# A change to a kernel

A Trainium2 kernel in Tile. Each change is traced through the code before it is run; then its result is given, and at the end why.

## The inputs

From the reference program:

~~~python
kernel_name = 'mk_conv_preact_d2_conv_nchw48_42d280'
~~~

The reference program's inputs, by name, type and shape:

~~~text
x: float32 [1, 48, 256, 256]
L0_conv_w_qkv: float32 [144, 48]
L0_conv_w_dw: float32 [144, 1, 3, 3]
L0_conv_temperature: float32 [8, 1, 1]
L0_conv_w_proj: float32 [48, 48]
L1_conv_Ws: float32 [3, 64, 64]
L1_conv_Hs: float32 [3, 64, 64]
L1_conv_Cs: float32 [3, 48, 48]
~~~

## The kernel

This version passes the check below. Parts that the changes do not touch are left out, as marked.

~~~python
from contextlib import ExitStack
import concourse.bass as bass
import concourse.tile as tile
from concourse import mybir
from concourse._compat import with_exitstack
from concourse.masks import make_identity
F32 = mybir.dt.float32
F32R = mybir.dt.float32r
AF = mybir.ActivationFunctionType
ALU = mybir.AluOpType
AX = mybir.AxisListType
PSUM = bass.MemoryType.PSUM
DRAM = bass.MemoryType.DRAM
C = 48
H = W = 256
HALF = H // 2
P2 = 2 * C
KS = 4
KK = KS * KS
NH = 8
HD = C * KK // NH
NT = (H // KS) * (W // KS)
NBORDER = (H // KS + 2) * (W // KS + 2) - NT
EPS = 1e-5
TMAX = 60.0
CH = 7
CR = 9
HC = 3 * C // NH
NP1 = CH * HC
PX = W // KS
# ... lines 31 to 33 left out
GROUPS = [(0, H0), (H0, NH)]
NOT = 3
TP = 256
T3 = 3
WS = 64
# ... lines 39 to 54 left out
):
    nc = tc.nc
    xc = x.rearrange("b c y x -> (b c) y x")
    oc = out.rearrange("b c y x -> (b c) y x")
    const = ctx.enter_context(tc.tile_pool(name="const", bufs=1))
    dram = ctx.enter_context(tc.tile_pool(name="dram", bufs=1, space=DRAM))
    TR = 2 * CR * KS + (CH - 1) * CR * KS
    CN = CR * PX
    t1 = [dram.tile([(h1 - h0) * HC, TR, W + 2], F32, name=f"t1_{h0}") for h0, h1 in GROUPS]
    qkv = [dram.tile([3, CH, HC * KK, CN + PX], F32, name=f"qkv{h}") for h in range(NH)]
    os_ = dram.tile([NT // TP, C * KK, TP], F32, name="os_")
    x1s = dram.tile([C, H, W], F32, name="x1s")
    ident = const.tile([128, 128], F32, name="ident")
    make_identity(nc, ident)
    ones = const.tile([C, 128], F32, name="ones")
    nc.vector.memset(ones, 1.0)
    gm = const.tile([P2, P2], F32, name="gm")
    nc.scalar.dma_start(out=gm, in_=gmat)
    wq = const.tile([P2, 2 * M0], F32, name="wq")
    nc.vector.memset(wq, 0.0)
    wr = const.tile([64 + C, M1], F32, name="wr")
    wp = const.tile([P2, P2], F32, name="wp")
    nc.vector.memset(wp, 0.0)
    for s in range(2):
        r = slice(s * C, (s + 1) * C)
        for h in range(NH if s == 0 else H0):
            o = s * M0 + h * HC if h < H0 else (h - H0) * HC
            nc.scalar.dma_start(
                out=(wq[r] if h < H0 else wr[0:C])[:, o : o + HC].rearrange("c (z e) -> c z e", z=3),
                in_=w_qkvT.rearrange("c (z h e) -> h c z e", z=3, h=NH)[h],
            )
        nc.scalar.dma_start(out=wp[r, r], in_=w_projT)
    dwt = const.tile([NP1, NH, 9], F32, name="dwt")
    dws = w_dw.rearrange("(z h e) i a b -> z e h (i a b)", z=3, h=NH)
    for z in range(3):
        for j in range(CH):
            p = j * HC + z * 6
            nc.sync.dma_start(out=dwt[p : p + 6], in_=dws[z])
    tb = const.tile([1, NH], F32, name="tb")
    nc.scalar.dma_start(out=tb, in_=temp.rearrange("h a b -> (a b) h"))
    tabs = const.tile([1, 2], F32, name="tabs")
    nc.vector.tensor_reduce(tabs[:, 0:1], tb, AX.X, ALU.max)
    nc.vector.tensor_reduce(tabs[:, 1:2], tb, AX.X, ALU.min, negate=True)
    tlarge = const.tile([1, 1], F32, name="tlarge")
    nc.vector.tensor_reduce(tlarge, tabs, AX.X, ALU.max)
    large = const.tile([1, 1], mybir.dt.int32, name="large")
    nc.vector.tensor_single_scalar(large, tlarge, TMAX, ALU.is_gt)
    nmx = const.tile([128, NH * NT // 128], F32, name="nmx")
    nc.vector.memset(nmx, 0.0)
    mean0 = const.tile([P2, 1], F32, name="mean0")
    rstd0 = const.tile([P2, 1], F32, name="rstd0")
    mean1 = const.tile([P2, 1], F32, name="mean1")
    rstd1 = const.tile([P2, 1], F32, name="rstd1")
    bias = const.tile([128, 2], F32, name="bias")
    same = const.tile([NP1, NP1], F32, name="same")
    nmul = const.tile([NP1, NH], F32, name="nmul")
    nadd = const.tile([NP1, 1], F32, name="nadd")
    def group_stats(st, mean, rstd, pool, pspool):
        mv = pool.tile([P2, 2], F32, name="mv")
        nc.vector.bn_aggr(mv, st.rearrange("p n s -> p (n s)"))
        pm = pspool.tile([P2, 1], F32, name="pm", tag="pstat")
        nc.tensor.matmul(pm, lhsT=gm, rhs=mv[:, 0:1], start=True, stop=True)
        nc.vector.tensor_copy(mean, pm)
        d = pool.tile([P2, 1], F32, name="gsd")
        nc.vector.tensor_sub(d, mv[:, 0:1], mean)
        e = pool.tile([P2, 1], F32, name="gse")
        nc.vector.scalar_tensor_tensor(e, d, d, mv[:, 1:2], ALU.mult, ALU.add)
        pv = pspool.tile([P2, 1], F32, name="pv", tag="pstat")
        nc.tensor.matmul(pv, lhsT=gm, rhs=e, start=True, stop=True)
        f = pool.tile([P2, 1], F32, name="gsf")
        nc.vector.tensor_scalar_add(f, pv, EPS)
        g = pool.tile([P2, 1], F32, name="gsg")
        nc.scalar.activation(g, f, AF.Sqrt)
        nc.vector.reciprocal(rstd, g)
        return mv, e
    def pointwise(ps, dst, xs, on_vector=False):
        nc.tensor.matmul(ps[: 2 * M0], lhsT=wq, rhs=xs.rearrange("p a b -> p (a b)"), start=True, stop=True)
        src = ps[: 2 * M0].rearrange("p (a b) -> p a b", a=2)
        dst = dst[:, :, 1 : W + 1]
        if on_vector:
            nc.vector.tensor_scalar_add(dst, src, bias[: 2 * M0, 0:1])
        else:
            nc.scalar.activation(dst, src, AF.Identity, bias=bias[: 2 * M0, 0:1])
    def both_halves(t, y, n, base=0):
        return [t[:, base + s * HALF + y : base + s * HALF + y + n, :] for s in range(2)]
    class Strip:
        def __init__(self, j):
            self.j = j
        def load(self):
            self.xs = cv.tile([64 + C, 2, W], F32, name="xs", bufs=3)
            for s, rows in enumerate(both_halves(xc, 2 * self.j, 2)):
                nc.sync.dma_start(out=self.xs[s * 64 : s * 64 + C], in_=rows)
        def run(self, ps):
            self.ot = ots[self.j % len(ots)]
            for s in range(2):
# ... lines 150 to 159 left out
        def store(self):
            for s, rows in enumerate(both_halves(t1[1], 2 * self.j, 2, base=1)):
                nc.sync.dma_start(out=rows, in_=self.ot[:, 2 * s : 2 * s + 2, :])
    class Depthwise:
        def __init__(self, h, r, pool=None):
            self.h, self.r = h, r
            self.pool, self.bufs = (pool, 4) if pool else (cv, 1)
        def load(self, engs=None):
            g = [i for i, (h0, h1) in enumerate(GROUPS) if h0 <= self.h < h1][0]
            c0 = (self.h - GROUPS[g][0]) * HC
            self.pad = self.pool.tile([NP1, KS + 2, W + 2], F32, name="pad", bufs=2 * self.bufs)
            rows = t1[g][c0 : c0 + HC, self.r * KS : self.r * KS + CH * CR * KS, :]
            rows = rows.rearrange("c (j y) x -> j c y x", j=CH)[:, :, : KS + 2, :]
            if engs:
                for j in range(CH):
                    engs[j % len(engs)].dma_start(out=self.pad[j * HC : (j + 1) * HC], in_=rows[j])
            else:
                nc.sync.dma_start(out=self.pad, in_=rows)
        def first(self):
            self.acc = self.pool.tile([NP1, KS, W], F32, name="acc", bufs=2)
            nc.scalar.mul(self.acc, self.pad[:, 0:KS, 0:W], dwt[:, self.h, 0:1])
        def taps_on_tensor(self, diag, ps):
            for i in range(2):
                for tap in range(9):
# ... lines 184 to 193 left out
        def tap(self, tap):
            dy, dx = divmod(tap, 3)
            nc.vector.scalar_tensor_tensor(
                self.acc,
                self.pad[:, dy : dy + KS, dx : dx + W],
                dwt[:, self.h, tap : tap + 1],
                self.acc,
                ALU.mult,
                ALU.add,
            )
        def square(self):
            self.sq = self.pool.tile([NP1, KS, W], F32, name="sq", tag="t4" if self.bufs == 1 else "sq", bufs=self.bufs)
            nc.scalar.activation(self.sq, self.acc, AF.Square)
        def reduce(self):
            self.ss = self.pool.tile([NP1, PX], F32, name="ss", bufs=self.bufs)
            nc.vector.tensor_reduce(self.ss, self.sq.rearrange("p a (x b) -> p x a b", b=KS), AX.XY, ALU.add)
        def norm(self):
            self.pn = one.tile([NP1, PX], F32, name="pn", tag="one")
            nc.tensor.matmul(self.pn, lhsT=same, rhs=self.ss, start=True, stop=True)
        def root(self, on_scalar=False):
            n = self.pool.tile([NP1, PX], F32, name="n", bufs=2)
            nc.vector.tensor_scalar_max(n, self.pn, 1e-24)
            y = self.pool.tile([NP1, PX], F32, name="y", bufs=2)
# ... lines 217 to 225 left out
            z = self.pool.tile([NP1, PX], F32, name="z", bufs=self.bufs)
# ... lines 227 to 232 left out
        def scale(self):
            self.o = self.pool.tile([NP1, KK, PX], F32, name="o", bufs=self.bufs)
            nc.vector.tensor_tensor(
                self.o.rearrange("p (a b) x -> p a b x", a=KS),
                self.acc.rearrange("p a (x b) -> p a b x", b=KS),
                self.y.rearrange("p (u v x) -> p u v x", u=1, v=1).to_broadcast([NP1, KS, KS, PX]),
                ALU.mult,
            )
        def high(self):
            self.oh = self.pool.tile([NP1, KK, PX], F32R, name="oh", bufs=self.bufs)
            nc.scalar.copy(self.oh, self.o)
        def low(self, eng=nc.vector):
            self.ol = self.pool.tile([NP1, KK, PX], F32R, name="ol", tag="t4", bufs=self.bufs)
            eng.tensor_sub(self.ol, self.o, self.oh.bitcast(F32))
        def store(self, parts=(0, 1, 2), eng=nc.gpsimd):
            px = slice(self.r * PX, (self.r + 1) * PX)
            for i in parts:
                eng.dma_start(
                    out=qkv[self.h][i].rearrange("j (c k) n -> (j c) k n", k=KK)[:, :, px],
                    in_=self.o if i == 2 else (self.ol if i else self.oh).bitcast(F32),
                )
    NB = NT // 128
    G = 2
    NM = NT // 512
    def load(to, src, n0, n1, eng=nc.sync):
        n = n0
        while n < n1:
            j = min(n // CN, CH - 1)
            m = min(n1, (j + 1) * CN if j < CH - 1 else NT)
            eng.dma_start(out=to[:, n - n0 : m - n0], in_=src[j, :, n - j * CN : m - j * CN])
            n = m
    def load_keys(kt, h, m, eng=nc.sync):
        col = m * 512, (m + 1) * 512
        k0, k1 = (qkv[h][i, :, HD : 2 * HD] for i in range(2))
        to = kt.bitcast(F32)
        load(to[0:HD, 0, :], k0, *col, eng)
        load(to[HD:128, 0, :], k1[:, 0:32], *col, eng)
        load(to[0:64, 1, :], k1[:, 32:], *col, eng)
        load(to[64:128, 1, :], k1[:, 32:], *col, eng)
    def load_queries(qt, h, g):
        col = g * 256, (g + 1) * 256
        to = qt.bitcast(F32)
        for i in range(2):
            qi = qkv[h][i, :, 0:HD]
            load(to[0:HD, i, :], qi, *col)
            load(to[HD:128, i, :], qi[:, 0:32], *col)
            load(to[i * 64 : (i + 1) * 64, 2, :], qi[:, 32:], *col)
    def logits(ps, qt, kts, q0, j):
        for i in range(2):
            for r in range(3):
                nc.tensor.matmul(
                    ps[:, i, :],
                    lhsT=qt[:, r, q0 : q0 + 128],
                    rhs=kts[2 * j + i][:, r // 2, :],
                    start=(r == 0),
                    stop=(r == 2),
                )
    def depthwise_all(h):
        rows = [Depthwise(h, r) for r in range(CR + 1)]
        rows[0].load()
        for i, d in enumerate(rows):
            if i < CR:
                rows[i + 1].load()
            d.first()
            for t in range(1, 9):
                d.tap(t)
            for f in (d.square, d.reduce, d.norm, d.root, d.scale, d.high, d.low, d.store):
                f()
    def depthwise_first():
        with tc.tile_pool(name="dg", bufs=1) as dg, tc.tile_pool(name="dps", bufs=3, space=PSUM) as dps:
            diag = dg.tile([NP1, 9, NP1], F32, name="diag")
# ... lines 304 to 307 left out
            def taps(r):
                if r in on_tensor:
                    rows[r].taps_on_tensor(diag, dps.tile([NP1, 2, 512], F32, name="dps"))
                else:
                    rows[r].first()
                    for t in range(1, 9):
                        rows[r].tap(t)
# ... lines 315 to 338 left out
    with tc.tile_pool(name="xn", bufs=1) as xnp, tc.tile_pool(name="cst", bufs=1) as cst, tc.tile_pool(
        name="nps", bufs=2, space=PSUM
    ) as nps, tc.tile_pool(name="pw", bufs=4, space=PSUM) as pw:
        zr = cst.tile([128, W + 2], F32, name="zr")
        nc.gpsimd.memset(zr, 0.0)
        for (h0, h1), t in zip(GROUPS, t1):
            for y in (0, H + 1):
                nc.gpsimd.dma_start(out=t[:, y, :], in_=zr[: (h1 - h0) * HC])
        xr = xnp.tile([P2, HALF, W], F32, name="xr")
        parts = [16] * 7 + [8, 4, 4]
        st0 = cst.tile([P2, HALF * W // 512, 6], F32, name="st0")
        for i, LR in enumerate(parts):
            j = sum(parts[:i])
            for s in range(2):
                eng = nc.sync if s == 0 else nc.scalar
                eng.dma_start(
                    out=xr[s * C : (s + 1) * C, j : j + LR, :], in_=xc[:, s * HALF + j : s * HALF + j + LR, :]
                )
            for i in range(0, LR, 2):
                nc.vector.bn_stats(st0[:, (j + i) // 2, :], xr[:, j + i : j + i + 2, :].rearrange("p a b -> p (a b)"))
        group_stats(st0, mean0, rstd0, cst, nps)
        nc.vector.tensor_scalar_mul(wq, wq, rstd0)
        nc.vector.tensor_scalar_mul(wr[0:C], wr[0:C], rstd0[0:C])
        nc.gpsimd.dma_start(out=wr[64 : 64 + C], in_=wr[0:C])
        for g, (w, k) in enumerate(((wq, P2), (wr, C))):
            m = w.shape[1]
            pb = nps.tile([128, 1], F32, name="pb0", tag="pstat")
            nc.tensor.matmul(pb[:m], lhsT=w[:k], rhs=mean0[:k], start=True, stop=True)
            nc.vector.tensor_scalar_mul(bias[:m, g : g + 1], pb[:m], -1.0)
        pick = cst.tile([2 * CH, NP1], F32, name="pick")
# ... lines 369 to 375 left out
        pk = nps.tile([NP1, NP1], F32, name="pk", bufs=1)
        nc.tensor.matmul(pk, lhsT=pick, rhs=pick, start=True, stop=True)
        nc.vector.tensor_copy(same, pk)
        row = cst.tile([1, NH + 1, NP1], F32, name="row")
        rv = row.rearrange("u i (j z c) -> u i j z c", j=CH, z=3)
# ... lines 381 to 387 left out
        pr = nps.tile([NP1, NH + 1], F32, name="pr", bufs=1)
        for i in range(NH + 1):
            nc.tensor.matmul(pr[:, i : i + 1], lhsT=row[:, i, :], rhs=ones[0:1, 0:1], start=True, stop=True)
        nc.vector.tensor_copy(nmul, pr[:, :NH])
        nc.vector.tensor_copy(nadd, pr[:, NH : NH + 1])
        OR = 8
        for y in range(0, HALF, OR):
            ot = xnp.tile([2 * M0, OR, W + 2], F32, name="ot0", bufs=4)
            nc.gpsimd.memset(ot[:, :, 0:1], 0.0)
            nc.gpsimd.memset(ot[:, :, W + 1 : W + 2], 0.0)
            for i in range(0, OR, 2):
                ps = pw.tile([128, 512], F32, name="pw")
                pointwise(ps, ot[:, i : i + 2, :], xr[:, y + i : y + i + 2, :], on_vector=(i // 2 % 2 == 1))
            for s, rows in enumerate(both_halves(t1[0], y, OR, base=1)):
                nc.sync.dma_start(out=rows, in_=ot[s * M0 : (s + 1) * M0])
    attention = ExitStack()
    cv = attention.enter_context(tc.tile_pool(name="cv", bufs=1))
    one = attention.enter_context(tc.tile_pool(name="one", bufs=2, space=PSUM))
    ots = [cv.tile([M1, 4, W + 2], F32, name=f"ot{i}") for i in range(NOT)]
    for t in ots:
        nc.gpsimd.memset(t[:, :, 0:1], 0.0)
        nc.gpsimd.memset(t[:, :, W + 1 : W + 2], 0.0)
    depthwise_first()
    with tc.If(nc.values_load(large) > 0):
        with tc.tile_pool(name="sps", bufs=2, space=PSUM) as sps:
            for j in range(HALF // 2):
                w = Strip(j)
                w.load()
                w.run(sps.tile([128, 2, 512], F32, name="sps"))
# ... lines 417 to 419 left out
        with tc.tile_pool(name="mk", bufs=NM) as mk, tc.tile_pool(name="mq", bufs=2) as mq, tc.tile_pool(
            name="mps", bufs=2, space=PSUM
        ) as mps:
            for h in range(NH):
                kts = []
                for m in range(NM):
                    kt = mk.tile([128, 2, 512], F32R, name="mkt")
                    load_keys(kt, h, m)
                    kts.append(kt)
                for nb in range(NB):
                    if nb % 2 == 0:
                        qt = mq.tile([128, 3, 256], F32R, name="mqt")
                        load_queries(qt, h, nb // 2)
                    mx = mq.tile([128, 4], F32, name="mx")
                    for j in range(4):
                        ps = mps.tile([128, 2, 512], F32, name="mps")
                        logits(ps, qt, kts, nb % 2 * 128, j)
                        cut = mq.tile([128, 1024], F32, name="cut")
# ... lines 438 to 442 left out
    with tc.tile_pool(name="ahead", bufs=2) as ah, tc.tile_pool(name="ae", bufs=3) as ae, tc.tile_pool(
        name="asm", bufs=6
    ) as asm, tc.tile_pool(name="ao", bufs=1) as ao, tc.tile_pool(name="big", bufs=3, space=PSUM) as big:
        MB = 8
        NK = NB // MB
        NG = NB // G
        keys, queries, values, oaccs = {}, {}, {}, {}
        def load_key(h, m, eng=nc.sync):
            keys[h, m] = ah.tile([128, 2, 512], F32R, name="kt", bufs=14)
            load_keys(keys[h, m], h, m, eng)
        def load_query(h, g):
            queries[h, g] = ah.tile([128, 3, 256], F32R, name="qt", bufs=2)
            load_queries(queries[h, g], h, g)
        def load_value(h, m):
            vt = ah.tile([HD, 4 * 128], F32, name="vt")
            load(vt, qkv[h][2, :, 2 * HD :], m * 512, (m + 1) * 512)
            values[h, m] = vt
        def turn(h, m):
            ps = one.tile([128, 4, HD], F32, name="pst", tag="one")
            for i in range(4):
                nc.tensor.transpose(ps[:, i, :], values[h, m][:, i * 128 : (i + 1) * 128], ident[:HD, :HD])
            vT = ah.tile([128, 4, HD], F32, name="vT", bufs=9)
            nc.scalar.copy(vT, ps)
            values[h, m] = vT
        e0 = ao.tile([128, NH * NB], F32, name="e0")
        nc.scalar.activation(e0, nmx, AF.Exp)
        def scores(h, nb):
            b = h * NB + nb
            e = ae.tile([128, NT], F32, name="e")
            zs = asm.tile([128, 4], F32, name="zs")
            kts = [keys[h, m] for m in range(NM)]
            for j in range(4):
                ps = big.tile([128, 2, 512], F32, name="big")
# ... lines 476 to 484 left out
        def normalised(h, nb, e, zs):
            b = h * NB + nb
            zt = asm.tile([128, 1], F32, name="zt")
            nc.vector.tensor_reduce(zt, zs, AX.X, ALU.add)
            zu = asm.tile([128, 1], F32, name="zu")
            nc.vector.scalar_tensor_tensor(zu, e0[:, b : b + 1], float(NBORDER), zt, ALU.mult, ALU.add)
            rz = asm.tile([128, 1], F32, name="rz")
            nc.vector.reciprocal(rz, zu)
            vn = asm.tile([128, HD], F32, name="vn")
            nc.vector.tensor_scalar_mul(vn, values[h, nb // 4][:, nb % 4, :], rz)
            return e, vn
        def weigh(h, g, blocks, k):
            ps = big.tile([128, 2, 512], F32, name="big")
# ... lines 498 to 508 left out
            if g == 0:
                oaccs[h, k] = ao.tile([128, 2, 4 * HD], F32, name="oacc", bufs=5)
                nc.vector.tensor_copy(oaccs[h, k], ps[:, :, : 4 * HD])
            else:
                nc.vector.tensor_add(oaccs[h, k], ps[:, :, : 4 * HD], oaccs[h, k])
        def store(h, m):
            pt = one.tile([HD, 4, 128], F32, name="pt", tag="one")
            for i in range(4):
                nc.tensor.transpose(pt[:, i, :], oaccs[h, m // 2][:, m % 2, i * HD : (i + 1) * HD], ident)
            oo = asm.tile([HD, 512], F32, name="oo", bufs=2)
            nc.scalar.copy(oo, pt.rearrange("p i n -> p (i n)"))
            for i in range(512 // TP):
                nc.gpsimd.dma_start(
                    out=os_[m * (512 // TP) + i, h * HD : (h + 1) * HD, :], in_=oo[:, i * TP : (i + 1) * TP]
                )
        load_query(0, 0)
        for m in range(NM):
            load_key(0, m, (nc.scalar, nc.sync, nc.gpsimd)[m % 3])
        for m in range(2):
            load_value(0, m)
            turn(0, m)
        strips = [[Strip(s)] if s < HALF // 2 else [] for s in range(NH * NG * NK + 2)]
        for s in range(2):
            for w in strips[s]:
                w.load()
        with tc.manual_schedule():
            load_query(0, 1)
            block = scores(0, 0)
            for h in range(NH):
                more = h + 1 < NH
                rows = {r: Depthwise(h + 1, r) for r in range(CR + 1)} if more else {}
                for g in range(NG):
                    p, d, n = rows.get(g - 2), rows.get(g - 1), rows.get(g)
                    if h == 0 and 0 < g <= 6:
                        load_value(0, g + 1)
                    if more and CR + 2 <= g < CR + 6:
                        for m in range(2):
                            load_value(h + 1, (g - CR - 2) * 2 + m)
                    if more and CR + 3 <= g < CR + 6:
                        for m in range(2):
                            load_key(h + 1, (g - CR - 3) * 2 + m)
                    blocks = [normalised(*block)]
                    block = scores(h, g * G + 1)
                    if more and g == NG - 1:
                        load_key(h + 1, 6)
                        load_key(h + 1, 7, nc.gpsimd)
                    if g + 2 < NG:
                        load_query(h, g + 2)
                    elif more:
# ... lines 558 to 580 left out
                    for k in range(NK):
# ... lines 582 to 588 left out
                        for w in strips[s]:
                            w.run(big.tile([128, 2, 512], F32, name="big"))
# ... lines 591 to 597 left out
                        if k == 2 and g + 1 in rows:
                            rows[g + 1].load()
                        if k == 3 and d:
                            d.scale()
                        if h == 0 and 0 < g <= 6 and k == 0:
                            turn(0, g + 1)
                        if more and CR + 2 <= g < CR + 6 and k in (0, 2):
                            turn(h + 1, (g - CR - 2) * 2 + k // 2)
                        if g == 0 and h > 0 and k == 0:
                            for m in range(6, 8):
                                store(h - 1, m)
                        if g == NG - 1 and k > 0:
                            for m in range(2 * k - 2, 2 * k):
                                store(h, m)
            for m in range(6, 8):
                store(NH - 1, m)
    attention.close()
    l1c = ctx.enter_context(tc.tile_pool(name="l1c", bufs=1))
    RP = TP // PX * KS
    NP = TP
    with tc.tile_pool(name="pj", bufs=3) as pj, tc.tile_pool(name="pjs", bufs=1) as pjs, tc.tile_pool(
        name="pps", bufs=3, space=PSUM
    ) as pps, tc.tile_pool(name="pp1", bufs=1, space=PSUM) as pp1:
        st1 = pjs.tile([P2, HALF * W // 512, 6], F32, name="st1")
        ov = os_.rearrange("t (c k) n -> t c k n", k=KK)
        for t in range(HALF // RP):
            ot = pj.tile([P2, KK, NP], F32, name="pot")
            xt = pj.tile([P2, RP, W], F32, name="pxt")
            for s in range(2):
                r = slice(s * C, (s + 1) * C)
                y0 = s * HALF + t * RP
                nc.sync.dma_start(out=ot[r], in_=ov[s * (NT // 2 // TP) + t])
                nc.sync.dma_start(out=xt[r], in_=xc[:, y0 : y0 + RP, :])
            xv = xt.rearrange("p (py ki) (px kj) -> p ki kj py px", ki=KS, kj=KS)
            for ki in range(KS):
                ps = pps.tile([P2, KS, NP], F32, name="pps")
                for i in range(0, KS, 2):
                    nc.tensor.matmul(
                        ps[:, i : i + 2, :],
                        lhsT=wp,
                        rhs=ot[:, ki * KS + i : ki * KS + i + 2, :],
                        start=True,
                        stop=True,
                    )
                nc.vector.tensor_add(
                    xv[:, ki], ps.rearrange("p k (py px) -> p k py px", py=RP // KS), xv[:, ki]
                )
            for i in range(0, RP, 2):
                nc.vector.bn_stats(
                    st1[:, (t * RP + i) // 2, :], xt[:, i : i + 2, :].rearrange("p a b -> p (a b)")
                )
            for s in range(2):
                y0 = s * HALF + t * RP
                nc.gpsimd.dma_start(out=x1s[:, y0 : y0 + RP, :], in_=xt[s * C : (s + 1) * C])
        gm2 = pjs.tile([P2, 64 + C], F32, name="gm2")
        nc.vector.memset(gm2, 0.0)
        for o in (0, 64):
            nc.vector.tensor_copy(gm2[:, o : o + C], gm[:, 0:C])
        mv1, e1 = group_stats(st1, mean1, rstd1, pjs, pp1)
        pc1 = pp1.tile([64 + C, 1], F32, name="pc1", tag="pstat")
        nc.tensor.matmul(pc1, lhsT=gm2, rhs=e1, start=True, stop=True)
        rstd2 = l1c.tile([64 + C, 1], F32, name="rstd2")
        nc.vector.tensor_scalar_add(rstd2, pc1, EPS)
        nc.scalar.activation(rstd2, rstd2, AF.Sqrt)
        nc.vector.reciprocal(rstd2, rstd2)
        csn = l1c.tile([64 + C, T3 * C], F32, name="csn")
        for s in range(2):
            nc.scalar.dma_start(
                out=csn[s * 64 : s * 64 + C].rearrange("c (t d) -> c t d", t=T3), in_=Cs.rearrange("t c d -> c t d")
            )
            r = slice(s * 64, s * 64 + C)
            nc.vector.tensor_scalar_mul(csn[r], csn[r], rstd2[r])
        mrow = pjs.tile([C, 128], F32, name="mrow")
        nc.vector.tensor_scalar_mul(mrow, ones, mean1[0:C])
        pb1 = pp1.tile([128, T3 * C], F32, name="pb1")
        nc.tensor.matmul(pb1, lhsT=mrow, rhs=csn[0:C], start=True, stop=True)
        cbias = l1c.tile([128, T3 * C], F32, name="cbias")
        nc.vector.tensor_copy(cbias, pb1)
    with tc.tile_pool(name="lx", bufs=3) as lx, tc.tile_pool(name="lz", bufs=2) as lz, tc.tile_pool(
        name="lr", bufs=2
    ) as lr, tc.tile_pool(name="ly", bufs=4) as ly, tc.tile_pool(name="ps1", bufs=2, space=PSUM) as ps1, tc.tile_pool(
        name="ps2", bufs=2, space=PSUM
    ) as ps2, tc.tile_pool(name="ps3", bufs=1, space=PSUM) as ps3:
        wsb = lz.tile([128, T3, 128], F32, name="wsb", bufs=1)
        nc.vector.memset(wsb, 0.0)
        hsb = lz.tile([128, T3, WS], F32, name="hsb", bufs=1)
        for s in range(2):
            r = slice(s * WS, (s + 1) * WS)
            nc.scalar.dma_start(out=wsb[r, :, r], in_=Ws.rearrange("t w v -> w t v"))
            nc.scalar.dma_start(out=hsb[r], in_=Hs.rearrange("t h g -> h t g"))
        HW = WS // 2
        units = [(yw, xh) for yw in range(H // WS) for xh in range(2)]
        NQ = 3
        xqs, rts, zts, blks, parts = {}, {}, {}, {}, {}
        def load_x(u):
            yw, xh = units[u]
            xcol = slice(xh * 128, (xh + 1) * 128)
            xq = lx.tile([64 + C, HW, 128], F32, name="lxq")
            for s in range(2):
                y0 = yw * WS + s * HW
                nc.sync.dma_start(out=xq[s * 64 : s * 64 + C], in_=x1s[:, y0 : y0 + HW, xcol])
            xqs[u] = xq
        def load_rows(u):
            yw, xh = units[u]
            xcol = slice(xh * 128, (xh + 1) * 128)
            rt = lr.tile([128, NQ * 8, 128], F32, name="lrt")
            for s in range(2):
                nc.sync.dma_start(
                    out=rt[s * WS : (s + 1) * WS],
                    in_=x1s[s * 24 : (s + 1) * 24, yw * WS : (yw + 1) * WS, xcol].rearrange("c y x -> y c x"),
                )
            rts[u] = rt
        def over_c(u):
            xq = xqs[u]
            zt = zts[u] = lz.tile([128, T3 * C, WS], F32, name="lzt")
            zv = zt.rearrange("p k (s y) -> p s y k", s=2)
            for y0 in range(0, HW, 3):
                n = min(3, HW - y0)
                pa = ps1.tile([128, 2, 512], F32, name="pa")
                for i in range(n):
                    for s in range(2):
                        r = slice(s * 64, s * 64 + C)
                        nc.tensor.matmul(
                            pa[:, s, i * T3 * C : (i + 1) * T3 * C],
                            lhsT=xq[r, y0 + i, :],
                            rhs=csn[r],
                            start=True,
                            stop=True,
                        )
                nc.vector.tensor_tensor(
                    zv[:, :, y0 : y0 + n, :],
                    pa[:, :, : n * T3 * C].rearrange("p s (y k) -> p s y k", y=n),
                    cbias.rearrange("p (u v k) -> p u v k", u=1, v=1).to_broadcast([128, 2, n, T3 * C]),
                    ALU.subtract,
                )
                yield
        def over_w(u, c0, c1):
            yt = ly.tile([128, T3, 512], F32, name="lyt")
            for t in range(T3):
                pb = ps2.tile([128, 4, 128], F32, name="pb2")
                for i in range(4):
                    for s, c in enumerate((c0, c1)):
                        nc.tensor.matmul(
                            pb[s * WS : (s + 1) * WS, i, :],
                            lhsT=zts[u][:, t * C + c + i, :],
                            rhs=wsb[:, t, :],
                            start=True,
                            stop=True,
                        )
                nc.scalar.copy(yt[:, t, :], pb.rearrange("p i x -> p (i x)"))
            return yt
        def over_h(u, q):
            pc = ps3.tile([128, 2, 512], F32, name="pc")
            for t in range(T3):
                for b in range(2):
                    for s in range(2):
                        r = slice(s * WS, (s + 1) * WS)
                        nc.tensor.matmul(
                            pc[b * WS : (b + 1) * WS, s, :],
                            lhsT=hsb[r, t, :],
                            rhs=parts[u, q][b][r, t, :],
                            start=(t == 0),
                            stop=(t == T3 - 1),
                        )
            residual(u, q, pc)
        def residual(u, q, pc):
            yw, xh = units[u]
            rv = rts[u][:, q * 8 : (q + 1) * 8, :].rearrange("p i x -> p (i x)")
            nc.vector.tensor_add(rv, pc.rearrange("p b n -> p (b n)"), rv)
            for s in range(2):
                c0 = s * 24 + q * 8
                nc.gpsimd.dma_start(
                    out=oc[c0 : c0 + 8, yw * WS : (yw + 1) * WS, xh * 128 : (xh + 1) * 128].rearrange("c y x -> y c x"),
                    in_=rts[u][s * WS : (s + 1) * WS, q * 8 : (q + 1) * 8, :],
                )
        with tc.manual_schedule():
            for u in range(2):
                load_x(u)
            for _ in over_c(0):
                pass
            late = None
            for u in range(len(units)):
                load_rows(u)
                if u + 2 < len(units):
                    load_x(u + 2)
                ahead = over_c(u + 1) if u + 1 < len(units) else iter(())
                for q in range(NQ):
                    parts[u, q] = []
                    for b in range(2):
                        c0 = b * 24 + q * 8
                        parts[u, q].append(over_w(u, c0, c0 + 4))
                        for _ in range(2):
                            next(ahead, None)
                    if late:
                        over_h(*late)
                    late = u, q
            over_h(*late)
def kernel(**inputs):
    import numpy as _np
    import concourse.bacc as _bacc
    from concourse.bass_utils import run_bass_kernel_spmd as _run
    chan = _np.arange(P2) % C
    half = _np.arange(P2) // C
    gmat = (chan[:, None] // 3 == chan[None, :] // 3).astype(_np.float32) / _np.float32(6)
    hmat = (
        (half[:, None] == half[None, :]) & (chan[:, None] // 6 == chan[None, :] // 6)
    ).astype(_np.float32)
    chead = (chan[:, None] // 6 == _np.arange(NH)[None, :]).astype(_np.float32)
    given = [
        ("x", _np.asarray(inputs["x"])),
        ("w_qkvT", _np.asarray(inputs["L0_conv_w_qkv"]).T),
        ("w_dw", _np.asarray(inputs["L0_conv_w_dw"])),
        ("temp", _np.asarray(inputs["L0_conv_temperature"])),
        ("w_projT", _np.asarray(inputs["L0_conv_w_proj"]).T),
        ("Ws", _np.asarray(inputs["L1_conv_Ws"])),
        ("Hs", _np.asarray(inputs["L1_conv_Hs"])),
        ("Cs", _np.asarray(inputs["L1_conv_Cs"])),
        ("gmat", gmat),
        ("hmat", hmat),
        ("chead", chead),
    ]
    nc = _bacc.Bacc("TRN2", target_bir_lowering=False, num_devices=1)
    arrays, args = {}, []
    for name, a in given:
        a = _np.ascontiguousarray(a)
        arrays[f"in_{name}_dram"] = a
        args.append(nc.dram_tensor(f"in_{name}_dram", a.shape, mybir.dt.from_np(a.dtype), kind="ExternalInput").ap())
    args.append(nc.dram_tensor("out_0_dram", (1, C, H, W), F32, kind="ExternalOutput").ap())
    with tile.TileContext(nc) as tc:
        conv_preact_kernel(tc, *args)
    r = _run(nc, [arrays], core_ids=[0])
    return r.results[0]["out_0_dram"]
~~~

## The check

Each version is built for the chip and then run in the instruction-level simulator with its race detector on. The run must end, and the outputs must be finite and agree with the reference within bounds. A version can fail by a data race, a semaphore race, a deadlock, NaN or inf, wrong values, a read of memory that it has not written, or a refusal by the build. The simulator fills memory that was never written with NaN and refuses most reads of bytes that still belong to an earlier tile. Tile gives a tile its slot at its first write; tiles of one tag take their slots in the order in which the code first writes them, while other ready work may be reordered; a deadlock over slots is found when the kernel is built.

## Change 1, to the kernel above

~~~diff
--- before.py
+++ after.py
@@ -73,8 +73,7 @@
     wq = const.tile([P2, 2 * M0], F32, name="wq")
     nc.vector.memset(wq, 0.0)
     wr = const.tile([64 + C, M1], F32, name="wr")
-    wp = const.tile([P2, P2], F32, name="wp")
-    nc.vector.memset(wp, 0.0)
+    wp = const.tile([64 + C, C], F32, name="wp")
     for s in range(2):
         r = slice(s * C, (s + 1) * C)
         for h in range(NH if s == 0 else H0):
@@ -83,7 +82,7 @@
                 out=(wq[r] if h < H0 else wr[0:C])[:, o : o + HC].rearrange("c (z e) -> c z e", z=3),
                 in_=w_qkvT.rearrange("c (z h e) -> h c z e", z=3, h=NH)[h],
             )
-        nc.scalar.dma_start(out=wp[r, r], in_=w_projT)
+        nc.scalar.dma_start(out=wp[s * 64 : s * 64 + C], in_=w_projT)
     dwt = const.tile([NP1, NH, 9], F32, name="dwt")
     dws = w_dw.rearrange("(z h e) i a b -> z e h (i a b)", z=3, h=NH)
     for z in range(3):
@@ -103,30 +102,32 @@
     nc.vector.memset(nmx, 0.0)
     mean0 = const.tile([P2, 1], F32, name="mean0")
     rstd0 = const.tile([P2, 1], F32, name="rstd0")
-    mean1 = const.tile([P2, 1], F32, name="mean1")
-    rstd1 = const.tile([P2, 1], F32, name="rstd1")
+    mean1 = const.tile([64 + C, 1], F32, name="mean1")
+    rstd1 = const.tile([64 + C, 1], F32, name="rstd1")
     bias = const.tile([128, 2], F32, name="bias")
     same = const.tile([NP1, NP1], F32, name="same")
     nmul = const.tile([NP1, NH], F32, name="nmul")
     nadd = const.tile([NP1, 1], F32, name="nadd")
-    def group_stats(st, mean, rstd, pool, pspool):
-        mv = pool.tile([P2, 2], F32, name="mv")
+    def group_stats(st, g, mean, rstd, pool, pspool, parts):
+        n = g.shape[0]
+        mv = pool.tile([n, 2], F32, name="mv")
         nc.vector.bn_aggr(mv, st.rearrange("p n s -> p (n s)"))
-        pm = pspool.tile([P2, 1], F32, name="pm", tag="pstat")
-        nc.tensor.matmul(pm, lhsT=gm, rhs=mv[:, 0:1], start=True, stop=True)
+        def over_group(v):
+            ps = pspool.tile([n, 1], F32, name="pm", tag="pstat")
+            for i, r in enumerate(parts):
+                nc.tensor.matmul(ps, lhsT=g[r], rhs=v[r], start=(i == 0), stop=(i == len(parts) - 1))
+            return ps
+        pm = over_group(mv[:, 0:1])
         nc.vector.tensor_copy(mean, pm)
-        d = pool.tile([P2, 1], F32, name="gsd")
+        d = pool.tile([n, 1], F32, name="gsd")
         nc.vector.tensor_sub(d, mv[:, 0:1], mean)
-        e = pool.tile([P2, 1], F32, name="gse")
+        e = pool.tile([n, 1], F32, name="gse")
         nc.vector.scalar_tensor_tensor(e, d, d, mv[:, 1:2], ALU.mult, ALU.add)
-        pv = pspool.tile([P2, 1], F32, name="pv", tag="pstat")
-        nc.tensor.matmul(pv, lhsT=gm, rhs=e, start=True, stop=True)
-        f = pool.tile([P2, 1], F32, name="gsf")
+        pv = over_group(e)
+        f = pool.tile([n, 1], F32, name="gsf")
         nc.vector.tensor_scalar_add(f, pv, EPS)
-        g = pool.tile([P2, 1], F32, name="gsg")
-        nc.scalar.activation(g, f, AF.Sqrt)
-        nc.vector.reciprocal(rstd, g)
-        return mv, e
+        nc.scalar.activation(f, f, AF.Sqrt)
+        nc.vector.reciprocal(rstd, f)
     def pointwise(ps, dst, xs, on_vector=False):
         nc.tensor.matmul(ps[: 2 * M0], lhsT=wq, rhs=xs.rearrange("p a b -> p (a b)"), start=True, stop=True)
         src = ps[: 2 * M0].rearrange("p (a b) -> p a b", a=2)
@@ -356,7 +357,7 @@
                 )
             for i in range(0, LR, 2):
                 nc.vector.bn_stats(st0[:, (j + i) // 2, :], xr[:, j + i : j + i + 2, :].rearrange("p a b -> p (a b)"))
-        group_stats(st0, mean0, rstd0, cst, nps)
+        group_stats(st0, gm, mean0, rstd0, cst, nps, [slice(0, P2)])
         nc.vector.tensor_scalar_mul(wq, wq, rstd0)
         nc.vector.tensor_scalar_mul(wr[0:C], wr[0:C], rstd0[0:C])
         nc.gpsimd.dma_start(out=wr[64 : 64 + C], in_=wr[0:C])
@@ -401,7 +402,8 @@
             for s, rows in enumerate(both_halves(t1[0], y, OR, base=1)):
                 nc.sync.dma_start(out=rows, in_=ot[s * M0 : (s + 1) * M0])
     attention = ExitStack()
-    cv = attention.enter_context(tc.tile_pool(name="cv", bufs=1))
+    convolution = ExitStack()
+    cv = convolution.enter_context(tc.tile_pool(name="cv", bufs=1, side="right"))
     one = attention.enter_context(tc.tile_pool(name="one", bufs=2, space=PSUM))
     ots = [cv.tile([M1, 4, W + 2], F32, name=f"ot{i}") for i in range(NOT)]
     for t in ots:
@@ -521,6 +523,22 @@
                 nc.gpsimd.dma_start(
                     out=os_[m * (512 // TP) + i, h * HD : (h + 1) * HD, :], in_=oo[:, i * TP : (i + 1) * TP]
                 )
+        RP = TP // PX * KS
+        xts, pots = {}, {}
+        def image_rows(w, s, sub):
+            y = w * WS + s * 2 * RP + sub * RP
+            return slice(y, y + RP)
+        def load_input(xt, w, sub):
+            for s in range(2):
+                nc.sync.dma_start(
+                    out=xt[s * 64 : s * 64 + C, sub * RP : (sub + 1) * RP], in_=xc[:, image_rows(w, s, sub), :]
+                )
+        def load_output(ot, t):
+            for s in range(2):
+                nc.sync.dma_start(
+                    out=ot[s * 64 : s * 64 + C],
+                    in_=os_[t // 2 * 4 + s * 2 + t % 2].rearrange("(c k) n -> c k n", k=KK),
+                )
         load_query(0, 0)
         for m in range(NM):
             load_key(0, m, (nc.scalar, nc.sync, nc.gpsimd)[m % 3])
@@ -539,6 +557,14 @@
                 rows = {r: Depthwise(h + 1, r) for r in range(CR + 1)} if more else {}
                 for g in range(NG):
                     p, d, n = rows.get(g - 2), rows.get(g - 1), rows.get(g)
+                    if not more and g == 0:
+                        convolution.close()
+                        xw = ctx.enter_context(tc.tile_pool(name="xw", bufs=1, side="right"))
+                        early = ExitStack()
+                        pa = early.enter_context(tc.tile_pool(name="pa", bufs=1, side="right"))
+                        xts[0] = xw.tile([64 + C, 2 * RP, W], F32, name="xwt")
+                        for sub in range(2):
+                            load_input(xts[0], 0, sub)
                     if h == 0 and 0 < g <= 6:
                         load_value(0, g + 1)
                     if more and CR + 2 <= g < CR + 6:
@@ -609,73 +635,83 @@
                         if g == NG - 1 and k > 0:
                             for m in range(2 * k - 2, 2 * k):
                                 store(h, m)
+                        if not more and g == NG - 1 and k == 1:
+                            pots[0] = pa.tile([64 + C, KK, TP], F32, name="pa")
+                            load_output(pots[0], 0)
             for m in range(6, 8):
                 store(NH - 1, m)
     attention.close()
     l1c = ctx.enter_context(tc.tile_pool(name="l1c", bufs=1))
-    RP = TP // PX * KS
-    NP = TP
+    xk = ctx.enter_context(tc.tile_pool(name="xk", bufs=2))
+    gm2 = l1c.tile([64 + C, 64 + C], F32, name="gm2")
+    nc.vector.memset(gm2, 0.0)
+    for i in (0, 64):
+        for j in (0, 64):
+            nc.scalar.dma_start(out=gm2[i : i + C, j : j + C], in_=gmat[0:C, 0:C])
     with tc.tile_pool(name="pj", bufs=3) as pj, tc.tile_pool(name="pjs", bufs=1) as pjs, tc.tile_pool(
         name="pps", bufs=3, space=PSUM
     ) as pps, tc.tile_pool(name="pp1", bufs=1, space=PSUM) as pp1:
-        st1 = pjs.tile([P2, HALF * W // 512, 6], F32, name="st1")
-        ov = os_.rearrange("t (c k) n -> t c k n", k=KK)
-        for t in range(HALF // RP):
-            ot = pj.tile([P2, KK, NP], F32, name="pot")
-            xt = pj.tile([P2, RP, W], F32, name="pxt")
+        st1 = pjs.tile([64 + C, HALF * W // 512, 6], F32, name="st1")
+        def store_x1(w, sub, eng):
             for s in range(2):
-                r = slice(s * C, (s + 1) * C)
-                y0 = s * HALF + t * RP
-                nc.sync.dma_start(out=ot[r], in_=ov[s * (NT // 2 // TP) + t])
-                nc.sync.dma_start(out=xt[r], in_=xc[:, y0 : y0 + RP, :])
-            xv = xt.rearrange("p (py ki) (px kj) -> p ki kj py px", ki=KS, kj=KS)
-            for ki in range(KS):
-                ps = pps.tile([P2, KS, NP], F32, name="pps")
-                for i in range(0, KS, 2):
-                    nc.tensor.matmul(
-                        ps[:, i : i + 2, :],
-                        lhsT=wp,
-                        rhs=ot[:, ki * KS + i : ki * KS + i + 2, :],
-                        start=True,
-                        stop=True,
+                eng.dma_start(
+                    out=x1s[:, image_rows(w, s, sub), :], in_=xts[w][s * 64 : s * 64 + C, sub * RP : (sub + 1) * RP]
+                )
+        NTP = HALF // RP
+        with tc.manual_schedule(engines={mybir.EngineType.SP}):
+            for t in range(NTP):
+                w, sub = divmod(t, 2)
+                if t:
+                    pots[t] = pj.tile([64 + C, KK, TP], F32, name="pot")
+                    load_output(pots[t], t)
+                if w:
+                    if sub == 0:
+                        xts[w] = (pjs if w == 1 else xk).tile([64 + C, 2 * RP, W], F32, name="xk")
+                    load_input(xts[w], w, sub)
+                xt = xts[w][:, sub * RP : (sub + 1) * RP]
+                xv = xt.rearrange("p (py ki) (px kj) -> p ki kj py px", ki=KS, kj=KS)
+                for ki in range(KS):
+                    ps = pps.tile([128, KS, TP], F32, name="pps")
+                    for i in range(0, KS, 2):
+                        for s in range(2):
+                            nc.tensor.matmul(
+                                ps[s * 64 : s * 64 + C, i : i + 2, :],
+                                lhsT=wp[s * 64 : s * 64 + C],
+                                rhs=pots[t][s * 64 : s * 64 + C, ki * KS + i : ki * KS + i + 2, :],
+                                start=True,
+                                stop=True,
+                            )
+                    nc.vector.tensor_add(
+                        xv[:, ki],
+                        ps[: 64 + C].rearrange("p k (py px) -> p k py px", py=RP // KS),
+                        xv[:, ki],
                     )
-                nc.vector.tensor_add(
-                    xv[:, ki], ps.rearrange("p k (py px) -> p k py px", py=RP // KS), xv[:, ki]
-                )
-            for i in range(0, RP, 2):
-                nc.vector.bn_stats(
-                    st1[:, (t * RP + i) // 2, :], xt[:, i : i + 2, :].rearrange("p a b -> p (a b)")
-                )
-            for s in range(2):
-                y0 = s * HALF + t * RP
-                nc.gpsimd.dma_start(out=x1s[:, y0 : y0 + RP, :], in_=xt[s * C : (s + 1) * C])
-        gm2 = pjs.tile([P2, 64 + C], F32, name="gm2")
-        nc.vector.memset(gm2, 0.0)
-        for o in (0, 64):
-            nc.vector.tensor_copy(gm2[:, o : o + C], gm[:, 0:C])
-        mv1, e1 = group_stats(st1, mean1, rstd1, pjs, pp1)
-        pc1 = pp1.tile([64 + C, 1], F32, name="pc1", tag="pstat")
-        nc.tensor.matmul(pc1, lhsT=gm2, rhs=e1, start=True, stop=True)
-        rstd2 = l1c.tile([64 + C, 1], F32, name="rstd2")
-        nc.vector.tensor_scalar_add(rstd2, pc1, EPS)
-        nc.scalar.activation(rstd2, rstd2, AF.Sqrt)
-        nc.vector.reciprocal(rstd2, rstd2)
+                for i in range(0, RP, 2):
+                    nc.vector.bn_stats(
+                        st1[:, (t * RP + i) // 2, :], xt[:, i : i + 2, :].rearrange("p a b -> p (a b)")
+                    )
+                if w == 1:
+                    store_x1(w, sub, nc.gpsimd)
+            for w in (0, 2, 3):
+                for sub in range(2):
+                    store_x1(w, sub, nc.sync)
+        halves = [slice(s * 64, s * 64 + C) for s in range(2)]
+        group_stats(st1, gm2, mean1, rstd1, pjs, pp1, halves)
         csn = l1c.tile([64 + C, T3 * C], F32, name="csn")
         for s in range(2):
             nc.scalar.dma_start(
                 out=csn[s * 64 : s * 64 + C].rearrange("c (t d) -> c t d", t=T3), in_=Cs.rearrange("t c d -> c t d")
             )
             r = slice(s * 64, s * 64 + C)
-            nc.vector.tensor_scalar_mul(csn[r], csn[r], rstd2[r])
+            nc.vector.tensor_scalar_mul(csn[r], csn[r], rstd1[r])
         mrow = pjs.tile([C, 128], F32, name="mrow")
         nc.vector.tensor_scalar_mul(mrow, ones, mean1[0:C])
         pb1 = pp1.tile([128, T3 * C], F32, name="pb1")
         nc.tensor.matmul(pb1, lhsT=mrow, rhs=csn[0:C], start=True, stop=True)
         cbias = l1c.tile([128, T3 * C], F32, name="cbias")
         nc.vector.tensor_copy(cbias, pb1)
-    with tc.tile_pool(name="lx", bufs=3) as lx, tc.tile_pool(name="lz", bufs=2) as lz, tc.tile_pool(
-        name="lr", bufs=2
-    ) as lr, tc.tile_pool(name="ly", bufs=4) as ly, tc.tile_pool(name="ps1", bufs=2, space=PSUM) as ps1, tc.tile_pool(
+    early.close()
+    with tc.tile_pool(name="lz", bufs=2) as lz, tc.tile_pool(name="lr", bufs=3) as lr, tc.tile_pool(name="ly", bufs=3) as ly, tc.tile_pool(name="ps1", bufs=2, space=PSUM) as ps1, tc.tile_pool(
         name="ps2", bufs=2, space=PSUM
     ) as ps2, tc.tile_pool(name="ps3", bufs=1, space=PSUM) as ps3:
         wsb = lz.tile([128, T3, 128], F32, name="wsb", bufs=1)
@@ -686,29 +722,22 @@
             nc.scalar.dma_start(out=wsb[r, :, r], in_=Ws.rearrange("t w v -> w t v"))
             nc.scalar.dma_start(out=hsb[r], in_=Hs.rearrange("t h g -> h t g"))
         HW = WS // 2
-        units = [(yw, xh) for yw in range(H // WS) for xh in range(2)]
+        units = [(yw, xh) for yw in (0, 2, 3, 1) for xh in range(2)]
         NQ = 3
-        xqs, rts, zts, blks, parts = {}, {}, {}, {}, {}
-        def load_x(u):
+        rts, zts, parts = {}, {}, {}
+        def load_rows(u, q):
+            yw, xh = units[u]
+            rt = rts[u, q] = lr.tile([128, 8, 128], F32, name="lrt")
+            for s in range(2):
+                c0 = s * 24 + q * 8
+                nc.sync.dma_start(
+                    out=rt[s * WS : (s + 1) * WS],
+                    in_=x1s[c0 : c0 + 8, yw * WS : (yw + 1) * WS, xh * 128 : (xh + 1) * 128].rearrange("c y x -> y c x"),
+                )
+        def over_c(u):
             yw, xh = units[u]
             xcol = slice(xh * 128, (xh + 1) * 128)
-            xq = lx.tile([64 + C, HW, 128], F32, name="lxq")
-            for s in range(2):
-                y0 = yw * WS + s * HW
-                nc.sync.dma_start(out=xq[s * 64 : s * 64 + C], in_=x1s[:, y0 : y0 + HW, xcol])
-            xqs[u] = xq
-        def load_rows(u):
-            yw, xh = units[u]
-            xcol = slice(xh * 128, (xh + 1) * 128)
-            rt = lr.tile([128, NQ * 8, 128], F32, name="lrt")
-            for s in range(2):
-                nc.sync.dma_start(
-                    out=rt[s * WS : (s + 1) * WS],
-                    in_=x1s[s * 24 : (s + 1) * 24, yw * WS : (yw + 1) * WS, xcol].rearrange("c y x -> y c x"),
-                )
-            rts[u] = rt
-        def over_c(u):
-            xq = xqs[u]
+            xq = xts[yw]
             zt = zts[u] = lz.tile([128, T3 * C, WS], F32, name="lzt")
             zv = zt.rearrange("p k (s y) -> p s y k", s=2)
             for y0 in range(0, HW, 3):
@@ -719,7 +748,7 @@
                         r = slice(s * 64, s * 64 + C)
                         nc.tensor.matmul(
                             pa[:, s, i * T3 * C : (i + 1) * T3 * C],
-                            lhsT=xq[r, y0 + i, :],
+                            lhsT=xq[r, y0 + i, xcol],
                             rhs=csn[r],
                             start=True,
                             stop=True,
@@ -762,34 +791,36 @@
             residual(u, q, pc)
         def residual(u, q, pc):
             yw, xh = units[u]
-            rv = rts[u][:, q * 8 : (q + 1) * 8, :].rearrange("p i x -> p (i x)")
+            rv = rts[u, q].rearrange("p i x -> p (i x)")
             nc.vector.tensor_add(rv, pc.rearrange("p b n -> p (b n)"), rv)
             for s in range(2):
                 c0 = s * 24 + q * 8
                 nc.gpsimd.dma_start(
                     out=oc[c0 : c0 + 8, yw * WS : (yw + 1) * WS, xh * 128 : (xh + 1) * 128].rearrange("c y x -> y c x"),
-                    in_=rts[u][s * WS : (s + 1) * WS, q * 8 : (q + 1) * 8, :],
+                    in_=rts[u, q][s * WS : (s + 1) * WS],
                 )
         with tc.manual_schedule():
-            for u in range(2):
-                load_x(u)
             for _ in over_c(0):
                 pass
             late = None
             for u in range(len(units)):
-                load_rows(u)
-                if u + 2 < len(units):
-                    load_x(u + 2)
+                if u == 1:
+                    xts[1] = xw.tile([64 + C, HW, W], F32, name="xwt")
+                    for s in range(2):
+                        nc.sync.dma_start(
+                            out=xts[1][s * 64 : s * 64 + C], in_=x1s[:, WS + s * HW : WS + (s + 1) * HW, :]
+                        )
                 ahead = over_c(u + 1) if u + 1 < len(units) else iter(())
                 for q in range(NQ):
+                    load_rows(u, q)
                     parts[u, q] = []
                     for b in range(2):
                         c0 = b * 24 + q * 8
                         parts[u, q].append(over_w(u, c0, c0 + 4))
                         for _ in range(2):
                             next(ahead, None)
-                    if late:
-                        over_h(*late)
+                        if b == 0 and late:
+                            over_h(*late)
                     late = u, q
             over_h(*late)
 def kernel(**inputs):
~~~

### Trace

1. The hunks, in order.
- `wp` becomes `[64 + C, C]` = [112, 48], loses its memset, and is loaded at partitions 0:48 and 64:112.
- `mean1`, `rstd1` become [112, 1]. `group_stats` takes `g` and `parts` and accumulates one `pstat` PSUM tile over the parts.
- The first call passes `gm` with one part, `slice(0, 96)`.
- `cv` moves to its own stack on the right side.
- New helpers `image_rows`, `load_input`, `load_output`.
- At h = 7, g = 0: `cv` closes, pools `xw` and `pa` open, and `xts[0]` [112, 32, 256] is loaded.
- At h = 7, g = 15, k = 1: `pots[0]` [112, 16, 256] is loaded from `os_`.
- Projection: pool `xk` (2 slots), `gm2` [112, 112] from `gmat`, `st1` [112, 64, 6], `ps` [128, 4, 256], two matmuls per half-tile, one `tensor_add` over `[: 64 + C]`, `bn_stats` over all of `xt`, stores to `x1s`.
- Last stage: `lx` is removed, `lr` tiles are per (u, q), `ly` has 3 slots, `over_c` reads `xts[yw]`, `xts[1]` is reloaded into `xw`, and `over_h` moves under `b == 0`.

2. First `group_stats` call. Here n = 96 and there is one part, so the matmul has start and stop both true over partitions 0:96. `xr` is written at 0:48 and 48:96, so `st0`, `mv` and `e` are written on all 96 partitions. `f` is written by `tensor_scalar_add` before the in-place Sqrt. The numbers equal those of the old code.

3. Closing `cv` at h = 7, g = 0. Does anything still allocate from `cv` afterwards? `rows` is `{}` when `more` is false, so no Depthwise object exists. Strips exist for s < 64. NB = 32, NG = 16 and NK = 4 give 64 values of s per head, so the strips' runs end in head 0, if s counts as the list length `NH * NG * NK + 2` suggests. The line that forms s and the body of `run` are left out.

4. Early `load_output(pots[0], 0)`. Are the `os_` tiles written by then? The index `t // 2 * 4 + s * 2 + t % 2` gives 0 and 2 for t = 0. `store(h, m)` writes tiles 2m and 2m + 1. At g = 15, k = 1, `range(2 * k - 2, 2 * k)` is m = 0, 1, covering tiles 0 to 3 of head 7. Those stores stand above the load in the same k trip. Heads 0 to 6 stored m = 0, 1 in their own g = 15. `os_` is a pool tile in DRAM, so the load follows the stores.

5. Row mapping. RP = 256 // 64 × 4 = 16, and `os_` tile T holds image rows 16T to 16T + 15.
- t = 0: rows 0 and 32, tiles 0 and 2.
- t = 3 (w = 1, sub = 1): rows 80 and 112, tiles 5 and 7.
- t = 7: rows 208 and 240, tiles 13 and 15.
Rows and tiles agree in all three trips.

6. Which partitions of `xts[0]` are written? `load_input` has `out=xt[s * 64 : s * 64 + C, ...]`, that is 0:48 for s = 0 and 64:112 for s = 1. The tile has 112 partitions, so 48:64 get no DMA. The diff holds no memset of `xwt`, `xk` or `pps`. The only new memset is `nc.vector.memset(gm2, 0.0)`.

7. Which partitions of `ps` are written? The matmuls write `ps[s * 64 : s * 64 + C, i : i + 2, :]`, again 0:48 and 64:112. Each is 512 fp32, one bank: i = 0 in bank 0, i = 2 in bank 1. The Trainium skill, PSUM — Partial Sum Buffer, states that on the inactive partitions of a written quadrant only the written-bit is set and the data stays untouched. So 48:64 of `ps` receive nothing. The operands `wp` and `pots[t]` are sliced to the written halves, so the matmuls read only written bytes.

8. Who reads the gap? The first reader is at t = 0, ki = 0: `nc.vector.tensor_add(xv[:, ki], ps[: 64 + C]..., xv[:, ki])`. `xt = xts[w][:, sub * RP : (sub + 1) * RP]` slices only the row axis, so `xv` spans partitions 0:112. Both inputs include 48:64.
- For `xts[0]`, pool `xw` opens on the right side directly after `convolution.close()`. That space held `cv` tiles: `pad`, `acc`, `o`, `oh` with NP1 = 126 partitions, and `xs` with 112.
- For `ps`, the banks of `pps` were used before by `big`, `one`, `pw` and others, with tiles of 128 partitions.
No instruction writes partitions 48:64 under the names `xwt` or `pps` before this add. The read lands on bytes never written or still owned by an earlier tile. This holds on every schedule.

9. Following the gap further, had the read gone through. `bn_stats` carries the values into `st1[48:64]`, then `mv`, `d` and `e`. `over_group` reads `g[r]` and `v[r]` only for the `halves`, and `gm2` columns 48:64 are zero, so `mean1` and `rstd1` are fully written. `store_x1`, `csn[r]` and `xq[r, ...]` use the halves only. The gap would not reach the output, so the fault is the read itself, not a wrong result.

10. PSUM row tiles. The two s matmuls come from row tiles 0 and 64 and go into one bank, but on quadrants 0–1 and 2–3. The Trainium skill, PSUM — Partial Sum Buffer, quotes the vendor that different row tiles cannot access one bank at the same time, and its measured collision is for one bank and quadrant. A conflict report at t = 0 is possible, and it would come just ahead of the add. In `over_group` with `halves`, both row tiles write the same [112, 1] output, same bank and quadrants. That is the measured case, but it comes after the projection loop.

11. Slots. `xk` has 2 slots for w = 2 and 3, which live on into the last stage. The reload `xts[1] = xw.tile(...)` at u = 1 needs the single `xwt` slot. Its earlier readers, beside the `tensor_add` and `bn_stats` of t = 0 and 1, are `store_x1(0, ...)`, `over_c(0)` and `over_c(1)`. `over_c(1)` has 11 yields (32 rows in threes) and receives 3 × 2 × 2 = 12 `next` calls during u = 0, so it is fully issued first. For `ly`: tiles (q, 0) and (q, 1) are live when (q + 1, 0) is written, making 3. `over_h(late)` is issued before (q + 1, 1), which frees two. In the written order `lr` needs at most 2 of 3. No cycle appears.

12. Space per partition in the projection: `xw` 32, `pa` 16, `xk` 64, `pj` 48, `pjs` about 35 KiB, near 195 KiB plus constants of a few KiB, under about 208. Last stage: `xw` 32, `xk` 64, `lz` 72 + 2.25, `lr` 12, `ly` 18, about 200 KiB. `l1c` adds about 1.6 KiB and `const` roughly 4 KiB, whose M0 and M1 are left out, so the exact total cannot be formed. It is tight. During head 7, 48 KiB replace the footprint of `cv`.

13. Weighing. A refusal for space, or for the out-of-order pool closes, would come first, but the printed lines do not show one. The row-tile bank conflict of step 10 is possible only. The read of partitions 48:64 of `ps` and `xts[0]` in step 8 is certain on every schedule and falls at the first add of the projection. The run is expected to stop there on a read of memory not written by these tiles.

Verdict before the run: it reads memory that it has not written, or goes out of bounds (chance of passing: 7 in 100).

### Result

The version read memory that it had not written, or went out of bounds.

~~~text
RuntimeError: Attempt to read data for psum tensor pps_50544 (id: 3043) accessed memory that's potentially conflicting with
  - pt_50492 (line 517, id: 3041)
  - pt_50501 (line 517, id: 3042)
~~~

## Trying a fix

Step 8 found it: `pps_50544` is `ps[: 64 + C]`, whose partitions 48:64 still belong to `pt_50492` and `pt_50501`. Zero columns in `wp` and memsets under the input loads fill both operands. One full-height part then also removes step 10's row-tile overlap in `over_group`.

~~~diff
--- before.py
+++ after.py
@@ -74,5 +74,6 @@
     nc.vector.memset(wq, 0.0)
     wr = const.tile([64 + C, M1], F32, name="wr")
-    wp = const.tile([64 + C, C], F32, name="wp")
+    wp = const.tile([64 + C, 64], F32, name="wp")
+    nc.vector.memset(wp, 0.0)
     for s in range(2):
         r = slice(s * C, (s + 1) * C)
@@ -83,5 +84,5 @@
                 in_=w_qkvT.rearrange("c (z h e) -> h c z e", z=3, h=NH)[h],
             )
-        nc.scalar.dma_start(out=wp[s * 64 : s * 64 + C], in_=w_projT)
+        nc.scalar.dma_start(out=wp[s * 64 : s * 64 + C, 0:C], in_=w_projT)
     dwt = const.tile([NP1, NH, 9], F32, name="dwt")
     dws = w_dw.rearrange("(z h e) i a b -> z e h (i a b)", z=3, h=NH)
@@ -564,4 +565,5 @@
                         pa = early.enter_context(tc.tile_pool(name="pa", bufs=1, side="right"))
                         xts[0] = xw.tile([64 + C, 2 * RP, W], F32, name="xwt")
+                        nc.vector.memset(xts[0][32:64], 0.0)
                         for sub in range(2):
                             load_input(xts[0], 0, sub)
@@ -668,4 +670,5 @@
                     if sub == 0:
                         xts[w] = (pjs if w == 1 else xk).tile([64 + C, 2 * RP, W], F32, name="xk")
+                        nc.vector.memset(xts[w][32:64], 0.0)
                     load_input(xts[w], w, sub)
                 xt = xts[w][:, sub * RP : (sub + 1) * RP]
@@ -676,5 +679,5 @@
                         for s in range(2):
                             nc.tensor.matmul(
-                                ps[s * 64 : s * 64 + C, i : i + 2, :],
+                                ps[s * 64 : (s + 1) * 64, i : i + 2, :],
                                 lhsT=wp[s * 64 : s * 64 + C],
                                 rhs=pots[t][s * 64 : s * 64 + C, ki * KS + i : ki * KS + i + 2, :],
@@ -696,6 +699,5 @@
                 for sub in range(2):
                     store_x1(w, sub, nc.sync)
-        halves = [slice(s * 64, s * 64 + C) for s in range(2)]
-        group_stats(st1, gm2, mean1, rstd1, pjs, pp1, halves)
+        group_stats(st1, gm2, mean1, rstd1, pjs, pp1, [slice(0, 64 + C)])
         csn = l1c.tile([64 + C, T3 * C], F32, name="csn")
         for s in range(2):
~~~

Every partition that the add, `bn_stats` and `bn_aggr` read is now written: the two matmuls fill 0:128 and the memsets fill 32:64 before the loads overwrite 32:48. The gap stays zero and meets zero rows of `gm2`. `wp` grows by 64 bytes per partition, small beside the likely slack. What remains is a later fault that the first hid: the early pools, the reload into `xw`, or the projection's two row tiles in one bank. Chance of passing: 82 in 100.

The patched version passed the check.

The run confirms that partitions 48:64 of both add operands are now defined; it does not test the chip, where the patched version was not run. The patch cures the fault. It makes the s = 0 input load wait for a memset and gives up the two-part use of `parts`. The edit to `group_stats` was not run alone, so it is not proven necessary. The two projection matmuls still go from two row tiles into one bank.

## Why change 1 failed

The deciding rule is the check's: most reads of bytes that still belong to an earlier tile are refused under a new tile's name, this add's included. Before the change the projection wrote and read one dense range of 96 partitions, so no gap existed.

On a chip, the Trainium skill (PSUM — Partial Sum Buffer) states that unwritten bytes keep old data and stay readable. In the failing version the stale values stay in partitions 48:64, since `store_x1`, `over_group`, `csn[r]` and `xq[r, ...]` use the halves only, so for this read only the checker objects (not run). The accumulation over two row tiles into one bank and quadrants in `over_group` is a separate matter: for such writes of 1 or 2 columns that page reports silently wrong sums. The patched version passes one full-height part instead, which reads the gap too: the zero rows of `gm2` cancel any finite value there, and the patch's zeros keep those values finite.

The trace in hindsight. Steps 7 and 8 decided it. Step 3 rested on the left-out line that forms s; step 12 could not total without M0 and M1; step 8's ownership of the `xw` space by `cv` tiles was a guess, and the message names only the PSUM operand. Step 8 also speaks of earlier PSUM tiles of 128 partitions; `pt`, which the message names, has HD = 96, and these still cover 48:64. The first result settles that the build accepted space, slots and pool closes, and that no bank conflict stopped the run first. The two projection matmuls of step 10 remain in the patched version, whose pass settles nothing for the chip; the two-part accumulation in `over_group` is gone from it, and no run shows whether the check would have objected to it.

To carry over. When a change leaves a gap between the partitions that it writes, as here with halves at starts 0 and 64, check every instruction whose input spans the gap, and find who writes the gap's partitions (here 48:64) of each SBUF and PSUM tile it reads, under that tile's name.
